# A change to a kernel

A Trainium2 kernel in raw Bass. Each change is traced through the code before it is run; then its result is given, and at the end why.

## The inputs

From the reference program:

~~~python
kernel_name = 'mk_xattn_ffn_d2_seqx_r8_94c3e8'
~~~

The reference program's inputs, by name, type and shape:

~~~text
x: float32 [2, 512, 128]
ctx_1024: float32 [2, 77, 128]
fside_Bx16_0: float32 [2, 16]
L0_xattn_ln1_w: float32 [128]
L0_xattn_ln1_b: float32 [128]
L0_xattn_ln2_w: float32 [128]
L0_xattn_ln2_b: float32 [128]
L0_xattn_Wq: float32 [128, 1024]
L0_xattn_Wkv: float32 [128, 2048]
L0_xattn_Wout: float32 [1024, 128]
L0_ffn_Ws: float32 [128, 8]
L0_ffn_bs: float32 [8]
L0_ffn_W1: float32 [8, 128, 512]
L0_ffn_b1: float32 [8, 512]
L0_ffn_W2: float32 [8, 512, 128]
L0_ffn_b2: float32 [8, 128]
L1_xattn_Wq: float32 [128, 128]
L1_xattn_bq: float32 [128]
L1_xattn_Wk: float32 [128, 128]
L1_xattn_bk: float32 [128]
L1_xattn_Wv: float32 [128, 128]
L1_xattn_bv: float32 [128]
L1_ffn_router_weight: float32 [32, 128]
L1_ffn_router_bias: float32 [32]
L1_ffn_gate_w: float32 [32, 64, 128]
L1_ffn_up_w: float32 [32, 64, 128]
L1_ffn_down_w: float32 [32, 128, 64]
L1_ffn_shared_gate_w: float32 [128, 128]
L1_ffn_shared_up_w: float32 [128, 128]
L1_ffn_shared_down_w: float32 [128, 128]
~~~

## The kernel

This version passes the check below. Parts that the changes do not touch are left out, as marked.

~~~python
from contextlib import ExitStack
import concourse.bass as bass
from concourse import mybir
ALU = mybir.AluOpType
ACT = mybir.ActivationFunctionType
X = mybir.AxisListType.X
F32 = mybir.dt.float32
BF16 = mybir.dt.bfloat16
I32 = mybir.dt.int32
F32R = mybir.dt.float32r
P = 128
B = 2
T = 8
TB = T // B
N = T * P
J = 77
BJ = B * J
H, DH = 16, 64
PAIRS = H // 2
JM, JR = 64, J - 64
RG = 8 * JR
NC = PAIRS + 2
HB = [6, 6, 4]
E0, F0 = 8, 512
FC = F0 // P
CAP = N // E0
SEARCH = 10
NM = 7
E1, I1 = 32, 64
NG, GE = 4, 8
CH = E1 * I1 // P
CHS = CH + 1
LEAD = 6
NHU, NHW = LEAD + 2, 3
EPS = 1e-5
def block_kernel(nc, x, ctx, ctx_t, cols, f_pair, f_head, row, w_kv, wq_t, w_out, w1, w2, b2, l1w, gate, up, down,
                 out):
    es = ExitStack()
    with es:
        def sb(name, shape, dt=F32):
            return es.enter_context(nc.sbuf_tensor(name, shape, dt))
        def sem(name):
            return es.enter_context(nc.semaphore(name))
        ps = es.enter_context(nc.psum_tensor("ps", [P, 8, 512], F32))
        def bank(b, a=0, n=512, p=P):
            return ps[0:p, b, a:a + n]
        def bank16(b):
            return ps[:, b, :].bitcast(BF16)
        xs = sb("xs", [P, T, P])
        z = sb("z", [P, T, P])
        zT = sb("zT", [P, N])
# ... lines 52 to 54 left out
        rstd = sb("rstd", [P, T])
# ... lines 56 to 58 left out
        ones16 = sb("ones16", [P, P], BF16)
        ones_row = sb("ones_row", [1, P])
# ... lines 61 to 66 left out
        earlier = sb("earlier", [P, NG, NG])
# ... lines 68 to 71 left out
        fp = sb("fp", [2, 2 * PAIRS])
# ... lines 73 to 79 left out
        l1q, l1kT, l1vT, rwT = lw[:, 0:P], lw[:, P:2 * P], lw[:, 2 * P:3 * P], lw[:, 3 * P:3 * P + E1]
        rwS = lw[:, 3 * P + E1:3 * P + E1 + E0]
# ... lines 82 to 84 left out
        def part_of(at, size, pattern, dt=F32, **dims):
            return region[:, at:at + size].bitcast(dt).rearrange(pattern, **dims)
# ... lines 87 to 91 left out
        scl = sb("scl", [P, PAIRS, B])
# ... lines 93 to 118 left out
        S = part_of(0, T * E0 * P // 2, "p (t e s) -> p t e s", BF16, t=T, e=E0)
        ST = part_of(T * E0 * P // 2, T * E0 * P // 2, "p (t e s) -> p t e s", BF16, t=T, e=E0)
# ... lines 121 to 128 left out
        c1 = sb("c1", [1, BJ])
        M1 = sb("M1", [P, BJ])
# ... lines 131 to 134 left out
        sc = sb("sc", [P, B, TB, E1])
# ... lines 136 to 148 left out
        W = TB * P
        first = ExitStack()
        with first:
            gs = first.enter_context(nc.sbuf_tensor("gs", [P, CHS * P], F32))
            us = first.enter_context(nc.sbuf_tensor("us", [P, CHS * P], F32))
            vmain = gs[:, 0:PAIRS * B * P].rearrange("p (c b k) -> p c b k", c=PAIRS, b=B)
            vrem = us[:, 0:2 * B * 5 * RG].rearrange("p (q b k) -> p q b k", q=2, b=B)
            M = first.enter_context(nc.sbuf_tensor("M", [P, B, H, J], F32))
            U = first.enter_context(nc.sbuf_tensor("U", [P, B, NC, P], F32))
            kT = first.enter_context(nc.sbuf_tensor("kT", [P, PAIRS, B, J], F32))
            wo = first.enter_context(nc.sbuf_tensor("wo", [P, PAIRS, P], F32))
            M_hi = first.enter_context(nc.sbuf_tensor("M_hi", [P, B, H, J], F32R))
            M_lo = first.enter_context(nc.sbuf_tensor("M_lo", [P, B, H, J], F32R))
            zq_hi = first.enter_context(nc.sbuf_tensor("zq_hi", [P, N], F32R))
            zq_lo = first.enter_context(nc.sbuf_tensor("zq_lo", [P, N], F32R))
# ... lines 164 to 167 left out
        z_hi = sb("z_hi", [P, N], F32R)
        z_lo = sb("z_lo", [P, N], F32R)
        w1s = sb("w1s", [P, E0, F0])
        w2s = sb("w2s", [P, E0, FC, P])
        hu = part_of(0, NHU * W, "p (s q) -> p s q", s=NHU)
        hw = part_of(NHU * W, NHW * W, "p (s q) -> p s q", s=NHW)
        sg = part_of((NHU + NHW) * W, 2 * W, "p (s q) -> p s q", s=2)
        yT = region[:, (NHU + NHW + 2) * W:(NHU + NHW + 3) * W]
        UB = [7, 3, 4, 6]
        ld = {k: sem("ld_" + k) for k in ("x", "ctx", "ctx_t", "cols", "fp", "fh", "row", "wk", "wv", "wq", "wo",
                                          "l1w", "w1", "w2", "b2", "gate", "up", "down")}
        pool_step = sem("pool_step")
        consts_ready = sem("consts_ready")
        moe_consts_ready = sem("moe_consts_ready")
        dve_step = sem("dve_step")
        act_step = sem("act_step")
        ctx_stats = sem("ctx_stats")
        ctx_rstd = sem("ctx_rstd")
        ln_stats = sem("ln_stats")
        ln_rstd = sem("ln_rstd")
        z_ready = sem("z_ready")
        fexp_done = sem("fexp_done")
        zc_ready = sem("zc_ready")
        zcT_done = sem("zcT_done")
        scl_ready = sem("scl_ready")
        xnT_ready = sem("xnT_ready")
        k_done = sem("k_done")
# ... lines 195 to 201 left out
        ks_read = sem("ks_read")
# ... lines 203 to 205 left out
        zT_ready = sem("zT_ready")
# ... lines 207 to 227 left out
        lg_done = sem("lg_done")
# ... lines 229 to 242 left out
        pv_sum = sem("pv_sum")
# ... lines 244 to 255 left out
        zhi_ready = sem("zhi_ready")
# ... lines 257 to 266 left out
        sig_ready = sem("sig_ready")
# ... lines 268 to 283 left out
        def _(sp):
            sp.dma_start(c_nat[:], ctx.rearrange("b j d -> j b d")).then_inc(ld["ctx"], 16)
            sp.dma_start(cl[:], cols).then_inc(ld["cols"], 16)
            sp.dma_start(wqT[:], wq_t.rearrange("(c p) d -> p c d", p=P)).then_inc(ld["wq"], 16)
            sp.dma_start(wv[:], w_kv[:, H * DH:2 * H * DH]).then_inc(ld["wv"], 16)
            sp.dma_start(fh[:], f_head).then_inc(ld["fh"], 16)
            sp.dma_start(wo[:], w_out.rearrange("(c p) d -> p c d", p=P)).then_inc(ld["wo"], 16)
            sp.dma_start(rw[:], row.broadcast_to([P, E0 + P + E1])).then_inc(ld["row"], 16)
            sp.wait_ge(crp_ready, 1)
            for part in range(3):
                sp.dma_start(crow[part:part + 1, :, :, :], crp[:, part, :, :]).then_inc(crow_ready, 16)
            sp.dma_start(cT[:], ctx_t).then_inc(ld["ctx_t"], 16)
            sp.dma_start(lw[:], l1w).then_inc(ld["l1w"], 16)
            sp.dma_start(b2s[:].rearrange("p e d -> p (e d)"), b2.broadcast_to([P, E0 * P])).then_inc(ld["b2"], 16)
            sp.wait_ge(u_done, 5)
            sp.dma_start(gs[:], gate).then_inc(ld["gate"], 16)
            sp.dma_start(us[:], up).then_inc(ld["up"], 16)
            sp.dma_start(dn[:], down).then_inc(ld["down"], 16)
            sp.wait_ge(s_done, 2 * T)
            sp.wait_ge(pv_done, T)
            sp.dma_start(w1s[:], w1.rearrange("p (e f) -> p e f", e=E0)).then_inc(ld["w1"], 16)
            sp.dma_start(w2s[:], w2.rearrange("p (e c d) -> p e c d", e=E0, c=FC)).then_inc(ld["w2"], 16)
            for b in range(B):
                sp.wait_ge(yo_ready, b + 1)
                sp.dma_start(out[b].rearrange("(t p) d -> p t d", p=P), xs[:, TB * b:TB * b + TB, :])\
                  .then_inc(stored, 16)
            sp.wait_ge(stored, 16 * B)
        @block.gpsimd
        def _(pool):
            steps = [0]
            def link(ins):
                steps[0] += 1
                ins.then_inc(pool_step, 1)
                pool.wait_ge(pool_step, steps[0])
# ... lines 318 to 327 left out
            g.memset(ones_row[:], 1.0)
            g.memset(ones16[:], 1.0).then_inc(consts_ready, 1)
            pool.wait_ge(ctx_stats, 1)
            link(g.tensor_scalar(rstdc[:], mvc[:, :, 1], EPS, None, ALU.add))
# ... lines 332 to 334 left out
            def ln(a, b, count):
                pool.wait_ge(ln_stats, count)
                link(g.tensor_scalar(veps[:, a:b], mv[:, a:b, 1], EPS, None, ALU.add))
                return g.tensor_tensor(rstd[:, a:b], veps[:, a:b], neghalf[:, a:b], ALU.pow)
            pool.wait_ge(ln_stats, 1)
            link(g.tensor_scalar(veps[:], mv[:, :, 1], 1.0 + EPS, EPS * EPS, ALU.mult, ALU.add))
            g.tensor_tensor(rstd[:], veps[:], neghalf[:], ALU.pow).then_inc(ln_rstd, 1)
            pool.wait_ge(ks_read, 1)
            for part in range(2):
                link(g.tensor_copy(crp[:, part], cr[:, part]))
# ... lines 345 to 358 left out
            def low_parts(b):
                pool.wait_ge(mhi_ready, b + 1)
                g.tensor_tensor(M_lo[:, b], M[:, b], M_hi[:, b].bitcast(F32), ALU.subtract).then_inc(mlo_ready, 1)
                pool.wait_ge(zqhi_ready, b + 1)
                r = slice(512 * b, 512 * b + 512)
                g.tensor_tensor(zq_lo[:, r], zT[:, r], zq_hi[:, r].bitcast(F32), ALU.subtract).then_inc(zqlo_ready, 1)
            low_parts(0)
            for i in range(T):
# ... lines 367 to 378 left out
                if i == T - 2:
                    ln(0, TB, 2).then_inc(ln_rstd, 1)
            ln(TB, T, 3).then_inc(ln_rstd, 1)
            pool.wait_ge(z_ready, 2 * T)
            for part in range(2):
# ... lines 384 to 398 left out
            for part in range(3):
                e = esel[part * E1:(part + 1) * E1, :]
                link(g.affine_select(out=e, in_=e, compare_op=ALU.is_ge, fill=0.0, base=0,
                                     pattern=[[1, CH * P]], channel_multiplier=-I1))
# ... lines 403 to 405 left out
            for k in range(2):
                for b in range(B):
                    ln(TB * b, TB * b + TB, 4 + 2 * k + b).then_inc(ln_rstd, 1)
            for b in range(B):
                pool.wait_ge(zhi_ready, b + 1)
                r = slice(512 * b, 512 * b + 512)
                g.tensor_tensor(z_lo[:, r], zT[:, r], z_hi[:, r].bitcast(F32), ALU.subtract).then_inc(zlo_ready, 1)
        @block.scalar
        def _(act):
            a = nc.scalar
            act.dma_start(wk[:], w_kv[:, 0:H * DH]).then_inc(ld["wk"], 16)
            act.dma_start(xs[:], x).then_inc(ld["x"], 16)
            act.dma_start(fp[:], f_pair).then_inc(ld["fp"], 16)
            act.wait_ge(consts_ready, 1)
            a.activation(ident16[:], ident[:], ACT.Copy).then_inc(ident16_ready, 1)
            for k in range(3):
                act.wait_ge(m_done, 2 * k + 1)
                nh = min(3, 8 - 3 * k)
                for b in range(B):
                    src = bank(3 + k, 0, nh * BJ).rearrange("p (h b j) -> p h b j", h=nh, b=B)
                    ins = a.activation(M[:, b, 6 * k:6 * k + 2 * nh:2, :], src[:, :, b, :], ACT.Copy)
                ins.then_inc(m_even, 1)
            act.wait_ge(ld["cols"], 16)
            for half in range(2):
                act.wait_ge(zT_done, half + 1)
                a.activation(zT[:, 512 * half:512 * half + 512], bank(7 if half == 0 else 2), ACT.Identity,
                             bias=cl[:, 3:4], scale=cl[:, 2:3]).then_inc(zT_ready, 1)
            def high_parts(b):
                if b == 0:
                    act.wait_ge(m_even, 3)
                    act.wait_ge(m_odd, 3)
                    act.wait_ge(zT_ready, 2)
                a.activation(M_hi[:, b], M[:, b], ACT.Copy).then_inc(mhi_ready, 1)
                a.activation(zq_hi[:, 512 * b:512 * b + 512], zT[:, 512 * b:512 * b + 512], ACT.Copy)\
                 .then_inc(zqhi_ready, 1)
            high_parts(0)
            act.wait_ge(vzero, 1)
            for k in range(4):
                act.wait_ge(vrem_ready, k + 1)
                for h2 in range(2):
                    r = slice(DH * h2, DH * h2 + DH)
# ... lines 447 to 449 left out
            def u_copy(k):
                b, half = divmod(k, 2)
                act.wait_ge(u_done, k + 1)
                a.activation(U[:, b, 4 * half:4 * half + 4, :],
                             bank(UB[k]).rearrange("p (c d) -> p c d", c=4), ACT.Copy).then_inc(u_main, 1)
            def exps(i):
                s = i % 2
                act.wait_ge(sub_done, 2 * i + 1)
                a.activation(pe_[:, s, 0:12, :], pe_[:, s, 0:12, :], ACT.Exp).then_inc(exp_done, 1)
                act.wait_ge(sub_done, 2 * i + 2)
                a.activation(pe_[:, s, 12:16, :], pe_[:, s, 12:16, :], ACT.Exp).then_inc(exp_done, 1)
            def evac(i):
                s = i % 2
                if i >= 2:
                    act.wait_ge(pv_done, i - 1)
                for k in range(3):
                    act.wait_ge(t_done, 3 * i + k + 1)
                    if k < 2:
                        a.activation(pT[:, s, 4 * k:4 * k + 4, :], bank(3 + k).rearrange("p (c q) -> p c q", c=4),
                                     ACT.Copy).then_inc(pT_ready, 1)
                    else:
                        a.activation(pT[0:RG, s, 8:10, :],
                                     bank(5, 0, 256, RG).rearrange("p (c q) -> p c q", c=2),
                                     ACT.Copy).then_inc(pT_ready, 1)
            def zcopy(half, k):
                act.wait_ge(zT_done, 2 * k + half + 1)
                a.activation(zT[:, 512 * half:512 * half + 512], bank(half), ACT.Copy).then_inc(zT_ready, 1)
            u_copy(0)
            exps(0)
# ... lines 479 to 488 left out
            zcopy(1, 1)
            act.wait_ge(lgs_ready, 1)
            a.activation(lg[:], lg[:], ACT.Exp).then_inc(lge_ready, 1)
            for t in range(T):
                act.wait_ge(st_done, t + 1)
                a.activation(ST[:, t].rearrange("p e s -> p (e s)"), bank16(3 + t % 2), ACT.Copy)\
                 .then_inc(ST_ready, 1)
            act.wait_ge(gather_done, 1)
            for half in range(2):
                a.activation(xin[:, 4 * half:4 * half + 4, :], bank(half).rearrange("p (e s) -> p e s", e=4),
                             ACT.Copy).then_inc(xin_ready, 1)
            for e in range(E0):
                act.wait_ge(h_done, e + 1)
                if e >= 2:
                    act.wait_ge(y_done, e - 1)
                for f in range(FC):
                    ins = a.activation(hg[:, e % 2, f, :], bank(5 + e % 2, P * f, P), ACT.Gelu_apprx_tanh,
# ... lines 506 to 509 left out
            for b in range(B):
                act.wait_ge(p1s_ready, b + 1)
                a.activation(p1[:, b], p1[:, b], ACT.Exp).then_inc(p1_ready, 1)
            for b in range(B):
                act.wait_ge(p1T_done, b + 1)
                a.activation(p1T[:, b], bank(3 + 3 * b, 0, TB * P, J), ACT.Copy).then_inc(p1T_ready, 1)
            for b in range(B):
                zcopy(b, 3)
                a.activation(z_hi[:, 512 * b:512 * b + 512], bank(b), ACT.Copy).then_inc(zhi_ready, 1)
            for b in range(B):
                act.wait_ge(rl_done, b + 1)
                a.activation(sc[:, b], bank(7, TB * E1 * b, TB * E1).rearrange("p (t e) -> p t e", t=TB), ACT.Sigmoid)\
                 .then_inc(sig_ready, 1)
            def weights_copy(b):
                act.wait_ge(wt_done, b + 1)
                a.activation(wT[:, 512 * b:512 * b + 512], bank16(7)[0:3 * E1, 512:1024], ACT.Copy)\
                 .then_inc(wT_ready, 1)
            for n in range(B * CHS):
                if n in (LEAD, CHS):
                    weights_copy(int(n == CHS))
                act.wait_ge(g_done, n + 1)
                if n >= 2:
                    act.wait_ge(hu_ready, n - 1)
                a.activation(sg[:, n % 2, :], bank(n % 2), ACT.Silu).then_inc(sg_ready, 1)
        @block.tensor
        def _(pe):
            mm = nc.tensor.matmul
            tr = nc.tensor.transpose
            pe.wait_ge(consts_ready, 1)
            pe.wait_ge(ld["fp"], 16)
            mm(bank(7, 0, 16), pair_sel[:], fp[:], start=True, stop=True).then_inc(fexp_done, 1)
            pe.wait_ge(zc_ready, 1)
            pe.wait_ge(scl_ready, 1)
            for b in range(B):
                ins = tr(bank(7, 64 + J * b, J), zc[:, b, :], ident[0:J, 0:J])
            ins.then_inc(zcT_done, 1)
            pe.wait_ge(xnT_ready, 1)
            pe.wait_ge(ld["wk"], 16)
            for k in range(3):
                for c in range(3 * k, min(3 * k + 3, PAIRS)):
                    ins = mm(bank(k, BJ * (c - 3 * k), BJ), wk[:, P * c:P * c + P], xnT[:], start=True, stop=True)
                ins.then_inc(k_done, 1)
            pe.wait_ge(wks_ready, 1)
            mm(bank(7, 0, BJ, H), wks[:], xnT[:], start=True, stop=True).then_inc(ks_done, 1)
            def trans_half(half, b, count):
                pe.wait_ge(z_ready, count)
                for t in range(4):
                    ins = tr(bank(b, P * t, P), z[:, 4 * half + t, :], ident[:])
                ins.then_inc(zT_done, 1)
            pe.wait_ge(ld["wq"], 16)
            for k in range(3):
                pe.wait_ge(kT_ready, k + 1)
                for h2 in range(2):
                    r = slice(DH * h2, DH * h2 + DH)
                    for c in range(3 * k, min(3 * k + 3, PAIRS)):
                        ins = mm(bank(3 + k if h2 == 0 else [6, 0, 1][k], BJ * (c - 3 * k), BJ), wqT[r, c, :],
                                 kT[r, c].rearrange("p b j -> p (b j)"), start=True, stop=True)
                    ins.then_inc(m_done, 1)
                if k == 1:
                    pe.wait_ge(ks_read, 1)
                    trans_half(0, 7, 4)
            trans_half(1, 2, 8)
            pe.wait_ge(ld["wv"], 16)
            for k in range(4):
                if k < 3:
                    pe.wait_ge(m_even, k + 1)
                else:
                    pe.wait_ge(m_odd, 1)
                for c in range(2 * k, 2 * k + 2):
                    ins = mm(bank(3 + k, BJ * (c - 2 * k), BJ), wv[:, P * c:P * c + P], xnT[:], start=True, stop=True)
                ins.then_inc(v_done, 1)
            def u_mains():
                pe.wait_ge(ld["wo"], 16)
                pe.wait_ge(vmain_ready, 4)
                pe.wait_ge(vrem_ready, 4)
                for k in range(4):
                    b, half = divmod(k, 2)
                    for c in range(4):
                        p = 4 * half + c
                        ins = mm(bank(UB[k], P * c, P), vmain[:, p, b, :], wo[:, p, :], start=True, stop=True)
                    ins.then_inc(u_done, 1)
            def u_rems():
                for b in range(B):
                    for q in range(2):
                        for c in range(4):
                            ins = mm(bank(5, P * (2 * b + q), P, RG), vrem[:, q, b, RG * c:RG * c + RG],
                                     wo[:, 4 * q + c, :], start=(c == 0), stop=(c == 3))
                ins.then_inc(u_done, 1)
            def scores(i):
                b = i // TB
                if i == 0:
                    pe.wait_ge(m_even, 3)
                    pe.wait_ge(m_odd, 3)
                    pe.wait_ge(zT_ready, 2)
                    pe.wait_ge(crow_ready, 16 * 3)
                if i == 2 or i == TB:
# ... lines 606 to 624 left out
            def turn(i):
                s = i % 2
                pe.wait_ge(nrm_done, i + 1)
                if i == 0:
                    pe.wait_ge(u_main, 4)
                    pe.wait_ge(u_rem, 1)
                else:
                    pe.wait_ge(pT_ready, 3 * i)
                for k in range(3):
                    for c in range(4 * k, min(4 * k + 4, NC)):
                        if c < PAIRS:
                            ins = tr(bank(3 + k, P * (c % 4), P), pn[:, s, P * c:P * c + P], ident[:])
                        else:
                            q = c - PAIRS
                            ins = tr(bank(5, P * q, P, RG), pn[:, s, H * JM + RG * q:H * JM + RG * q + RG], ident[:])
                    ins.then_inc(t_done, 1)
            def attend(i):
                s, b = i % 2, i // TB
                if i >= 2:
                    pe.wait_ge(x1_ready, i - 1)
                for c in range(NC):
                    if c % 4 == 0:
                        pe.wait_ge(pT_ready, 3 * i + c // 4 + 1)
                    r = P if c < PAIRS else RG
                    ins = mm(bank(6 + s, 0, P), pT[0:r, s, c, :], U[0:r, b, c, :], start=(c == 0), stop=(c == NC - 1))
                ins.then_inc(pv_done, 1)
# ... lines 651 to 653 left out
            u_rems()
            for i in range(2, T + 2):
                if i < T:
                    scores(i)
                if i == T + 1:
                    pe.wait_ge(sub_done, 2 * T)
                    trans_half(0, 0, T + 4)
                turn(i - 2)
                attend(i - 2)
            pe.wait_ge(ld["l1w"], 16)
            pe.wait_ge(ld["ctx_t"], 16)
            mm(bank(3, 0, BJ), l1kT, cT[:], start=True, stop=True).then_inc(l1k_done, 1)
            for b in range(B):
                ins = mm(bank(4, P * b, P, J), cT[:, J * b:J * b + J], l1vT, start=True, stop=True)
            ins.then_inc(l1v_done, 1)
            pe.wait_ge(l1k_ready, 1)
            mm(bank(5, 0, BJ), l1q, k1T[:], start=True, stop=True)
            mm(bank(5, 256, BJ, 1), cl[:, 4:5], k1T[:], start=True, stop=True).then_inc(l1m_done, 1)
            trans_half(1, 1, T + 8)
            pe.wait_ge(zT_ready, 4)
            for t in range(T):
                ins = mm(bank(2, E0 * t, E0), zT[:, P * t:P * t + P], rwS, start=True, stop=True)
            ins.then_inc(lg_done, 1)
            for k in range(SEARCH):
                pe.wait_ge(cmp_ready, k + 1)
                for t in range(T):
                    ins = mm(bank(7, 0, NM * E0), ones16[:], cmp[:, :, t, :], start=(t == 0), stop=(t == T - 1))
                ins.then_inc(cnt_done, 1)
            pe.wait_ge(ge_ready, 1)
            rank = bank(6, 0, 2 * T * E0).rearrange("p (g t e) -> p g t e", g=2, t=T)
            mm(rank, tri16[:], ge[:], start=True, stop=False, skip_group_check=True)
            for k in range(T - 1):
                for w in range(2):
                    mm(rank[:, w, k + 1:T, :], ones16[:],
                       ge[:, w, k, :].unsqueeze(1).broadcast_to([P, T - 1 - k, E0]),
                       start=False, stop=(k == T - 2), skip_group_check=True)
            for t in range(T):
                ins = mm(bank(7, 64, E0), ones16[:], ge[:, 0, t, :], start=(t == 0), stop=(t == T - 1))
            ins.then_inc(rank_done, 1)
            pe.wait_ge(zp_ready, 1)
            pe.wait_ge(prp_ready, 1)
            pe.wait_ge(ident16_ready, 1)
            for t in range(T):
                pe.wait_ge(S_ready, t + 1)
                for half in range(2):
                    for part in range(3):
                        ins = mm(bank(half), zp[:, part, t, :],
                                 S[:, t, 4 * half:4 * half + 4, :].rearrange("p e s -> p (e s)"),
                                 start=(t == 0 and part == 0), stop=(t == T - 1 and part == 2))
                for e in range(E0):
                    ins = mm(bank(2, 3 * e, 3), S[:, t, e, :], prp[:, t, e, :], start=(t == 0 and e == 0),
                             stop=(t == T - 1), skip_group_check=True)
                if t == T - 1:
                    ins.then_inc(gather_done, 1)
# ... lines 708 to 712 left out
            def expert_h(e):
                if e == 0:
                    pe.wait_ge(ld["w1"], 16)
                pe.wait_ge(xin_ready, e // 4 + 1)
                if e >= 2:
                    pe.wait_ge(hg_ready, e - 1)
                for f in range(FC):
                    ins = mm(bank(5 + e % 2, P * f, P), w1s[:, e, P * f:P * f + P], xin[:, e, :], start=True, stop=True)
                ins.then_inc(h_done, 1)
            def expert_y(e):
                if e == 0:
                    pe.wait_ge(ld["w2"], 16)
                pe.wait_ge(hg_ready, e + 1)
                if e >= 1:
                    pe.wait_ge(yp_ready, e)
                for f in range(FC):
                    ins = mm(bank(7, 128, P), hg[:, e % 2, f, :], w2s[:, e, f, :], start=(f == 0), stop=(f == FC - 1))
                ins.then_inc(y_done, 1)
            def scatter(e):
                pe.wait_ge(yp_ready, e + 1)
                if e == 0:
                    pe.wait_ge(ST_ready, T)
                for t in range(T):
                    for part in range(3):
                        ins = mm(bank(3 + t // 4, P * (t % 4), P), ST[:, t, e, :], yp[:, e % 2, part, :],
                                 start=(e == 0 and part == 0 and t % 4 == 0), stop=(e == E0 - 1),
                                 skip_group_check=True)
                    if t % 4 == 3:
                        ins.then_inc(sc_done, 1)
            expert_h(0)
            for e in range(E0):
                if e + 1 < E0:
                    expert_h(e + 1)
                expert_y(e)
                if e > 0:
                    scatter(e - 1)
            scatter(E0 - 1)
            pe.wait_ge(l1m_ready, 1)
            pe.wait_ge(l1v_ready, 1)
            pe.wait_ge(x2_ready, 1)
            for b in range(B):
                trans_half(b, b, 2 * T + 4 * b + 4)
            for b in range(B):
                pe.wait_ge(zT_ready, 5 + b)
                for t in range(TB):
                    mm(bank(2 + 2 * b, J * t, J), zT[:, P * (TB * b + t):P * (TB * b + t) + P], M1[:, J * b:J * b + J],
                       start=True, stop=False)
                    ins = mm(bank(2 + 2 * b, J * t, J), ones_row[:], c1[:, J * b:J * b + J], start=False, stop=True)
                ins.then_inc(s1_done, 1)
            for b in range(B):
                pe.wait_ge(p1_ready, b + 1)
                for t in range(TB):
                    ins = tr(bank(3 + 3 * b, P * t, P, J), p1[:, b, t, :], ident[:])
                ins.then_inc(p1T_done, 1)
            for b in range(B):
                pe.wait_ge(p1T_ready, b + 1)
                for t in range(TB):
                    ins = mm(bank(5 + 2 * b, P * t, P), p1T[:, b, P * t:P * t + P], v1[:, b, :], start=True, stop=True)
                ins.then_inc(pv1_done, 1)
            for b in range(B):
                trans_half(b, b, 3 * T + 4 * b + 4)
            pe.wait_ge(zT_ready, 8)
            pe.wait_ge(gate_split, 2)
            pe.wait_ge(ld["down"], 16)
            pe.wait_ge(esel_ready, 3)
            for b in range(B):
                if b == 1:
                    pe.wait_ge(sig_ready, 1)
                for t in range(TB):
                    q = TB * b + t
                    ins = mm(bank(7, E1 * q, E1), zT[:, P * q:P * q + P], rwT, start=True, stop=True)
                ins.then_inc(rl_done, 1)
            pe.wait_ge(sig_ready, 2)
            def weights(b):
                pe.wait_ge(wp_ready, b + 1)
                for t in range(TB):
                    ins = tr(bank16(7)[0:3 * E1, 512 + P * t:512 + P * t + P],
                             wp[:, t].rearrange("p a e -> p (a e)"), ident16[:])
                ins.then_inc(wt_done, 1)
            def by_parts(to, hi, lo, c, b):
                w, r = slice(P * c, P * c + P), slice(512 * b, 512 * b + 512)
                mm(to, hi[:, w], z_hi[:, r], start=True, stop=False)
                mm(to, hi[:, w], z_lo[:, r], start=False, stop=False)
                return mm(to, lo[:, w], z_hi[:, r], start=False, stop=True)
            def gate_up(n):
                b, c = divmod(n, CHS)
                if c == 0:
                    pe.wait_ge(zhi_ready, b + 1)
                    pe.wait_ge(zlo_ready, b + 1)
                if n >= 2:
                    pe.wait_ge(sg_ready, n - 1)
                by_parts(bank(n % 2), gate_hi, gate_lo, c, b).then_inc(g_done, 1)
                if n >= 2:
                    pe.wait_ge(hu_ready, n - 1)
                by_parts(bank(2 + n % 2), up_hi, up_lo, c, b).then_inc(u1_done, 1)
            def spread(n):
                b, c = divmod(n, CHS)
                if c == CH:
                    return
                m = CH * b + c
                if m >= 2:
                    pe.wait_ge(hw_ready, m - 1)
                pe.wait_ge(wT_ready, b + 1)
                mm(bank(4 + m % 2), esel[:, P * c:P * c + P], wT[:, 512 * b:512 * b + 512], start=True, stop=True)\
                    .then_inc(wb_done, 1)
            def down_mm(n):
                b, c = divmod(n, CHS)
                if c < CH:
                    pe.wait_ge(hw_ready, CH * b + c + 1)
                    rhs = hw[:, (CH * b + c) % NHW, :]
                else:
                    pe.wait_ge(hu_ready, n + 1)
                    rhs = hu[:, n % NHU, :]
                if c == 0 and b == 1:
                    pe.wait_ge(yT_ready, 1)
                mm(bank(6), dn[:, P * c:P * c + P], rhs, start=(c == 0), stop=(c == CH)).then_inc(dn_done, 1)
            def turn_back(b):
                pe.wait_ge(yT_ready, b + 1)
                pe.wait_ge(wT_ready, 2)
                for t in range(TB):
                    ins = tr(bank(7, P * t, P), yT[:, P * t:P * t + P], ident[:])
                ins.then_inc(yt_done, 1)
# ... lines 835 to 849 left out
        def _(dve):
            v = nc.vector
            steps = [0]
            def link(ins):
                steps[0] += 1
                ins.then_inc(dve_step, 1)
                dve.wait_ge(dve_step, steps[0])
            def stats(t0, t1):
                for t in range(t0, t1):
                    ins = v.bn_stats(st[:, t, :], xs[:, t, :])
                link(ins)
                for t in range(t0, t1):
                    ins = v.bn_aggr(mv[:, t, :], st[:, t, :])
                return ins
            def norm(t0, t1, r):
                for t in range(t0, t1):
                    v.tensor_scalar(z[:, t, :], xs[:, t, :], mv[:, t, 0:1], r[:, t:t + 1], ALU.subtract, ALU.mult)\
                     .then_inc(z_ready, 1)
            dve.wait_ge(ld["ctx"], 16)
# ... lines 869 to 871 left out
            for b in range(B):
                ins = v.bn_aggr(mvc[:, b, :], stc[:, b, :])
            ins.then_inc(ctx_stats, 1)
            dve.wait_ge(ctx_rstd, 1)
            dve.wait_ge(ctx_stats, 1)
            for b in range(B):
                ins = v.tensor_scalar(zc[:, b, :], c_nat[:, b, :], mvc[:, b, 0:1], rstdc[:, b:b + 1], ALU.subtract,
                                      ALU.mult)
            ins.then_inc(zc_ready, 1)
            dve.wait_ge(ld["x"], 16)
            stats(0, T).then_inc(ln_stats, 1)
            dve.wait_ge(fexp_done, 1)
            v.tensor_scalar(scl[:], bank(7, 0, 16).rearrange("p (c b) -> p c b", b=B), 1.0, DH ** -0.5, ALU.add,
                            ALU.mult).then_inc(scl_ready, 1)
            dve.wait_ge(ld["cols"], 16)
            dve.wait_ge(zcT_done, 1)
            v.tensor_scalar(xnT[:], bank(7, 64, BJ), cl[:, 0:1], cl[:, 1:2], ALU.mult, ALU.add).then_inc(xnT_ready, 1)
            dve.wait_ge(ld["wk"], 16)
            v.tensor_reduce(wks[:], wk[:].rearrange("p (h d) -> p h d", h=H), X, ALU.add).then_inc(wks_ready, 1)
            dve.wait_ge(scl_ready, 1)
            for k in range(3):
                dve.wait_ge(k_done, k + 1)
                c0, c1_ = 3 * k, min(3 * k + 3, PAIRS)
                v.tensor_tensor(kT[:, c0:c1_], bank(k, 0, BJ * (c1_ - c0)).rearrange("p (c b j) -> p c b j", b=B, j=J),
                                scl[:, c0:c1_, :].unsqueeze(3).broadcast_to([P, c1_ - c0, B, J]), ALU.mult)\
                 .then_inc(kT_ready, 1)
                if k == 1:
                    dve.wait_ge(ln_rstd, 1)
                    norm(0, TB, rstd)
            dve.wait_ge(ks_done, 1)
            dve.wait_ge(ld["fh"], 16)
            for b in range(B):
                ins = v.tensor_scalar(cr[:, 0, b, :], bank(7, J * b, J, H), fh[:, b:b + 1], DH ** -0.5, ALU.mult,
                                      ALU.mult)
            ins.then_inc(ks_read, 1)
            norm(TB, T, rstd)
            for k in range(3):
                dve.wait_ge(m_done, 2 * k + 2)
                nh = min(3, 8 - 3 * k)
                for b in range(B):
                    src = bank([6, 0, 1][k], 0, nh * BJ).rearrange("p (h b j) -> p h b j", h=nh, b=B)
                    ins = v.tensor_copy(M[:, b, 6 * k + 1:6 * k + 2 * nh:2, :], src[:, :, b, :])
                ins.then_inc(m_odd, 1)
            dve.wait_ge(vzero, 1)
            for k in range(4):
                dve.wait_ge(v_done, k + 1)
                for h2 in range(2):
                    r = slice(DH * h2, DH * h2 + DH)
                    src = ps[r, 3 + k, 0:2 * BJ].rearrange("p (c b j) -> p c b j", c=2, b=B)
                    for c in range(2):
                        pp = (2 * k + c) % 4
                        at = RG * pp + 2 * JR * pp + JR * h2
                        ins = v.tensor_copy(vrem[r, k // 2, :, at:at + JR], src[:, c, :, JM:J])
                ins.then_inc(vrem_ready, 1)
            SG = [(0, 12), (12, 16)]
            def sbank(g):
                if g == 0:
                    return ps[:, 0:2, 0:6 * J].rearrange("p k (h j) -> p k h j", j=J)
                return ps[:, 2:3, 0:4 * J].rearrange("p k (h j) -> p k h j", j=J)
            def submax(i):
                s = i % 2
                for g, (a, b) in enumerate(SG):
                    dve.wait_ge(s_done, 2 * i + g + 1)
                    k = 2 - g
                    link(v.tensor_reduce(mx1[:, s, a:b].rearrange("p (k h) -> p k h", k=k), sbank(g), X, ALU.max))
                    if i >= 2:
                        dve.wait_ge(nrm_done, i - 1)
                    h = (b - a) // k
                    v.tensor_tensor(pe_[:, s, a:b, :].rearrange("p (k h) j -> p k h j", k=k), sbank(g),
                                    mx1[:, s, a:b].rearrange("p (k h) -> p k h", k=k).unsqueeze(3)
                                    .broadcast_to([P, k, h, J]), ALU.subtract).then_inc(sub_done, 1)
            def sums(i):
                s = i % 2
                dve.wait_ge(exp_done, 2 * i + 2)
                link(v.tensor_reduce(sm1[:, s, :], pe_[:, s], X, ALU.add))
                v.reciprocal(rc1[:, s, :], sm1[:, s, :]).then_inc(rc_ready, 1)
            def resid(i):
                dve.wait_ge(pv_done, i + 1)
                v.tensor_tensor(xs[:, i, :], xs[:, i, :], bank(6 + i % 2, 0, P), ALU.add).then_inc(x1_ready, 1)
                if i > 0:
                    dve.wait_ge(x1_ready, i)
                    ins = v.bn_stats(st[:, i - 1, :], xs[:, i - 1, :])
                    if i == TB:
                        link(ins)
            def aggregate(t0, t1):
                for t in range(t0, t1):
                    ins = v.bn_aggr(mv[:, t, :], st[:, t, :])
                ins.then_inc(ln_stats, 1)
            for i in range(T + 3):
                if 1 <= i <= T:
# ... lines 962 to 972 left out
                if i == T:
                    dve.wait_ge(ln_rstd, 2)
                    dve.wait_ge(ln_stats, 2)
                    norm(0, TB, rstd)
            dve.wait_ge(x1_ready, T)
# ... lines 978 to 983 left out
            v.tensor_tensor(v1[:], bank(4, 0, 2 * P, J).rearrange("p (b d) -> p b d", b=B),
                            bv_b[0:J].unsqueeze(1).broadcast_to([J, B, P]), ALU.add).then_inc(l1v_ready, 1)
            dve.wait_ge(l1m_done, 1)
            v.tensor_copy(c1[:], bank(5, 256, BJ, 1))
            v.tensor_copy(M1[:], bank(5, 0, BJ)).then_inc(l1m_ready, 1)
            dve.wait_ge(ln_rstd, 3)
            norm(TB, T, rstd)
            dve.wait_ge(moe_consts_ready, 1)
# ... lines 992 to 994 left out
            link(v.memset(best[:], 0.0))
            dve.wait_ge(lg_done, 1)
            bt = lambda a: a.unsqueeze(2).broadcast_to([P, T, E0])
            link(v.tensor_tensor(lg[:], bank(2, 0, T * E0).rearrange("p (t e) -> p t e", t=T),
# ... lines 999 to 1003 left out
            link(v.reciprocal(sm8[:, 2, :], sm8[:, 1, :]))
            v.tensor_tensor(pr[:], lg[:], bt(sm8[:, 2, :]), ALU.mult).then_inc(pr_ready, 1)
            dve.wait_ge(pr_ready, 1)
            for k in range(SEARCH):
# ... lines 1008 to 1037 left out
            v.tensor_reduce(pv[:], bank(2, 0, 3 * E0).rearrange("p (e a) -> p e a", a=3), X, ALU.add)\
             .then_inc(pv_sum, 1)
            dve.wait_ge(pv_sum, 1)
            dve.wait_ge(ld["b2"], 16)
            for e in range(E0):
# ... lines 1043 to 1052 left out
            for b in range(B):
                dve.wait_ge(sc_done, 2 * (E0 - 1) + b + 1)
                link(v.tensor_tensor(xs[:, TB * b:TB * b + TB, :], xs[:, TB * b:TB * b + TB, :],
                                     bank(3 + b).rearrange("p (t d) -> p t d", t=TB), ALU.add))
                stats(TB * b, TB * b + TB).then_inc(ln_stats, 1)
            v.memset(sm4[:], 0.0).then_inc(x2_ready, 1)
            for b in range(B):
                dve.wait_ge(ln_rstd, 4 + b)
                norm(TB * b, TB * b + TB, rstd)
            dve.wait_ge(x2_ready, 1)
# ... lines 1063 to 1072 left out
            for b in range(B):
# ... lines 1074 to 1080 left out
                dve.wait_ge(x3_ready, b + 1)
                stats(TB * b, TB * b + TB).then_inc(ln_stats, 1)
            for b in range(B):
                dve.wait_ge(ln_rstd, 6 + b)
                norm(TB * b, TB * b + TB, rstd)
            by_group = sf[:].rearrange("p t (g k) -> p (t g) k", g=NG)
            def route_groups(b):
                dve.wait_ge(sig_ready, b + 1)
                link(v.tensor_tensor(sf[:], sc[:, b], rb_b.unsqueeze(1).broadcast_to([P, TB, E1]), ALU.add))
                hi4 = a4[:, 0].rearrange("p t g k -> p (t g) k")
# ... lines 1091 to 1104 left out
            def route_mask(b):
                mine = a1[:, 0].unsqueeze(3).broadcast_to([P, TB, NG, NG])
                other = a1[:, 0].unsqueeze(2).broadcast_to([P, TB, NG, NG])
                v.tensor_tensor(gg[:, 0], other, mine, ALU.is_gt)
                link(v.tensor_tensor(gg[:, 1], other, mine, ALU.is_equal))
                link(v.tensor_tensor(gg[:, 1], gg[:, 1], earlier[:].unsqueeze(1).broadcast_to([P, TB, NG, NG]),
                                     ALU.mult))
                link(v.tensor_tensor(gg[:, 0], gg[:, 0], gg[:, 1], ALU.add))
                link(v.tensor_reduce(gm[:, 0], gg[:, 0], X, ALU.add))
                link(v.tensor_scalar(gm[:, 1], gm[:, 0], 2.0, None, ALU.is_lt))
                link(v.tensor_tensor(by_group, by_group, gm[:, 1].rearrange("p t g -> p (t g)").unsqueeze(2)
                                     .broadcast_to([P, TB * NG, GE]), ALU.mult))
# ... lines 1117 to 1144 left out
            def mul_up(n):
                dve.wait_ge(sg_ready, n + 1)
                dve.wait_ge(u1_done, n + 1)
                if n >= NHU and (n - NHU) % CHS == CH:
                    dve.wait_ge(dn_done, n - NHU + 1)
                v.tensor_tensor(hu[:, n % NHU, :], sg[:, n % 2, :], bank(2 + n % 2), ALU.mult).then_inc(hu_ready, 1)
            def mul_w(n):
                b, c = divmod(n, CHS)
                if c == CH:
                    return
                m = CH * b + c
                dve.wait_ge(hu_ready, n + 1)
                dve.wait_ge(wb_done, m + 1)
                if m >= NHW:
                    dve.wait_ge(dn_done, n - NHW + 1)
                v.tensor_tensor(hw[:, m % NHW, :], hu[:, n % NHU, :], bank(4 + m % 2), ALU.mult).then_inc(hw_ready, 1)
            def add_out(b):
                dve.wait_ge(yt_done, b + 1)
                v.tensor_tensor(xs[:, TB * b:TB * b + TB, :], xs[:, TB * b:TB * b + TB, :],
                                bank(7).rearrange("p (t d) -> p t d", t=TB), ALU.add).then_inc(yo_ready, 1)
            ROUTE = [route_groups, route_mask, route_top, route_weights]
# ... lines 1166 to 1183 left out
def kernel(**inputs):
# ... lines 1185 to 1215 left out
    for name, a in per.items():
        a = np.ascontiguousarray(a)
        arrays[f"in_{name}_dram"] = a
        args.append(nc.dram_tensor(f"in_{name}_dram", a.shape, mb.dt.from_np(a.dtype), kind="ExternalInput").ap())
    args.append(nc.dram_tensor("out_0_dram", (B, TB * P, P), F32, kind="ExternalOutput").ap())
# ... lines 1221 to 1224 left out
~~~

## The check

Each version is built for the chip and then run in the instruction-level simulator with its race detector on. The run must end, and the outputs must be finite and agree with the reference within bounds. A version can fail by a data race, a semaphore race, a deadlock, NaN or inf, wrong values, a read of memory that it has not written, or a refusal by the build. The simulator fills memory that was never written with NaN and refuses most reads of bytes that still belong to an earlier tile.

## Change 1, to the kernel above

~~~diff
--- before.py
+++ after.py
@@ -174,6 +174,7 @@
         sg = part_of((NHU + NHW) * W, 2 * W, "p (s q) -> p s q", s=2)
         yT = region[:, (NHU + NHW + 2) * W:(NHU + NHW + 3) * W]
         UB = [7, 3, 4, 6]
+        WARM = [12, 4, 8, 4, 12, 8, 18, 8, 3, 18]
         ld = {k: sem("ld_" + k) for k in ("x", "ctx", "ctx_t", "cols", "fp", "fh", "row", "wk", "wv", "wq", "wo",
                                           "l1w", "w1", "w2", "b2", "gate", "up", "down")}
         pool_step = sem("pool_step")
@@ -414,8 +415,8 @@
         def _(act):
             a = nc.scalar
             act.dma_start(wk[:], w_kv[:, 0:H * DH]).then_inc(ld["wk"], 16)
+            act.dma_start(fp[:], f_pair).then_inc(ld["fp"], 16)
             act.dma_start(xs[:], x).then_inc(ld["x"], 16)
-            act.dma_start(fp[:], f_pair).then_inc(ld["fp"], 16)
             act.wait_ge(consts_ready, 1)
             a.activation(ident16[:], ident[:], ACT.Copy).then_inc(ident16_ready, 1)
             for k in range(3):
@@ -518,7 +519,7 @@
                 a.activation(z_hi[:, 512 * b:512 * b + 512], bank(b), ACT.Copy).then_inc(zhi_ready, 1)
             for b in range(B):
                 act.wait_ge(rl_done, b + 1)
-                a.activation(sc[:, b], bank(7, TB * E1 * b, TB * E1).rearrange("p (t e) -> p t e", t=TB), ACT.Sigmoid)\
+                a.activation(sc[:, b], bank(7 - 2 * b, 0, TB * E1).rearrange("p (t e) -> p t e", t=TB), ACT.Sigmoid)\
                  .then_inc(sig_ready, 1)
             def weights_copy(b):
                 act.wait_ge(wt_done, b + 1)
@@ -535,11 +536,14 @@
         def _(pe):
             mm = nc.tensor.matmul
             tr = nc.tensor.transpose
+            def keep_clock(n, b):
+                for _ in range(n):
+                    mm(bank(b), ones16[:], ones16[:].unsqueeze(1).broadcast_to([P, 4, P]), start=True, stop=True)
             pe.wait_ge(consts_ready, 1)
+            keep_clock(WARM[0], 6)
             pe.wait_ge(ld["fp"], 16)
             mm(bank(7, 0, 16), pair_sel[:], fp[:], start=True, stop=True).then_inc(fexp_done, 1)
             pe.wait_ge(zc_ready, 1)
-            pe.wait_ge(scl_ready, 1)
             for b in range(B):
                 ins = tr(bank(7, 64 + J * b, J), zc[:, b, :], ident[0:J, 0:J])
             ins.then_inc(zcT_done, 1)
@@ -550,6 +554,7 @@
                     ins = mm(bank(k, BJ * (c - 3 * k), BJ), wk[:, P * c:P * c + P], xnT[:], start=True, stop=True)
                 ins.then_inc(k_done, 1)
             pe.wait_ge(wks_ready, 1)
+            pe.wait_ge(scl_ready, 1)
             mm(bank(7, 0, BJ, H), wks[:], xnT[:], start=True, stop=True).then_inc(ks_done, 1)
             def trans_half(half, b, count):
                 pe.wait_ge(z_ready, count)
@@ -565,10 +570,6 @@
                         ins = mm(bank(3 + k if h2 == 0 else [6, 0, 1][k], BJ * (c - 3 * k), BJ), wqT[r, c, :],
                                  kT[r, c].rearrange("p b j -> p (b j)"), start=True, stop=True)
                     ins.then_inc(m_done, 1)
-                if k == 1:
-                    pe.wait_ge(ks_read, 1)
-                    trans_half(0, 7, 4)
-            trans_half(1, 2, 8)
             pe.wait_ge(ld["wv"], 16)
             for k in range(4):
                 if k < 3:
@@ -578,6 +579,9 @@
                 for c in range(2 * k, 2 * k + 2):
                     ins = mm(bank(3 + k, BJ * (c - 2 * k), BJ), wv[:, P * c:P * c + P], xnT[:], start=True, stop=True)
                 ins.then_inc(v_done, 1)
+            pe.wait_ge(ks_read, 1)
+            trans_half(0, 7, 4)
+            trans_half(1, 2, 8)
             def u_mains():
                 pe.wait_ge(ld["wo"], 16)
                 pe.wait_ge(vmain_ready, 4)
@@ -660,7 +664,13 @@
                     trans_half(0, 0, T + 4)
                 turn(i - 2)
                 attend(i - 2)
+            def logits(half):
+                pe.wait_ge(zT_ready, 3 + half)
+                for t in range(TB * half, TB * half + TB):
+                    ins = mm(bank(2, E0 * t, E0), zT[:, P * t:P * t + P], rwS, start=True, stop=True)
+                return ins
             pe.wait_ge(ld["l1w"], 16)
+            logits(0)
             pe.wait_ge(ld["ctx_t"], 16)
             mm(bank(3, 0, BJ), l1kT, cT[:], start=True, stop=True).then_inc(l1k_done, 1)
             for b in range(B):
@@ -670,15 +680,15 @@
             mm(bank(5, 0, BJ), l1q, k1T[:], start=True, stop=True)
             mm(bank(5, 256, BJ, 1), cl[:, 4:5], k1T[:], start=True, stop=True).then_inc(l1m_done, 1)
             trans_half(1, 1, T + 8)
-            pe.wait_ge(zT_ready, 4)
-            for t in range(T):
-                ins = mm(bank(2, E0 * t, E0), zT[:, P * t:P * t + P], rwS, start=True, stop=True)
-            ins.then_inc(lg_done, 1)
+            keep_clock(WARM[1], 6)
+            logits(1).then_inc(lg_done, 1)
+            keep_clock(WARM[2], 6)
             for k in range(SEARCH):
                 pe.wait_ge(cmp_ready, k + 1)
                 for t in range(T):
                     ins = mm(bank(7, 0, NM * E0), ones16[:], cmp[:, :, t, :], start=(t == 0), stop=(t == T - 1))
                 ins.then_inc(cnt_done, 1)
+                keep_clock(WARM[3], 6)
             pe.wait_ge(ge_ready, 1)
             rank = bank(6, 0, 2 * T * E0).rearrange("p (g t e) -> p g t e", g=2, t=T)
             mm(rank, tri16[:], ge[:], start=True, stop=False, skip_group_check=True)
@@ -690,6 +700,7 @@
             for t in range(T):
                 ins = mm(bank(7, 64, E0), ones16[:], ge[:, 0, t, :], start=(t == 0), stop=(t == T - 1))
             ins.then_inc(rank_done, 1)
+            keep_clock(WARM[4], 3)
             pe.wait_ge(zp_ready, 1)
             pe.wait_ge(prp_ready, 1)
             pe.wait_ge(ident16_ready, 1)
@@ -739,6 +750,7 @@
                                  skip_group_check=True)
                     if t % 4 == 3:
                         ins.then_inc(sc_done, 1)
+            keep_clock(WARM[5], 5)
             expert_h(0)
             for e in range(E0):
                 if e + 1 < E0:
@@ -749,26 +761,33 @@
             scatter(E0 - 1)
             pe.wait_ge(l1m_ready, 1)
             pe.wait_ge(l1v_ready, 1)
+            pe.wait_ge(pv_sum, 1)
+            keep_clock(WARM[6], 7)
             pe.wait_ge(x2_ready, 1)
             for b in range(B):
                 trans_half(b, b, 2 * T + 4 * b + 4)
+                mm(bank(2 + 2 * b, 0, TB * J).rearrange("p (t j) -> p t j", t=TB), ones_row[:],
+                   c1[:, J * b:J * b + J].unsqueeze(1).broadcast_to([1, TB, J]), start=True, stop=False,
+                   skip_group_check=True)
             for b in range(B):
                 pe.wait_ge(zT_ready, 5 + b)
                 for t in range(TB):
-                    mm(bank(2 + 2 * b, J * t, J), zT[:, P * (TB * b + t):P * (TB * b + t) + P], M1[:, J * b:J * b + J],
-                       start=True, stop=False)
-                    ins = mm(bank(2 + 2 * b, J * t, J), ones_row[:], c1[:, J * b:J * b + J], start=False, stop=True)
+                    ins = mm(bank(2 + 2 * b, J * t, J), zT[:, P * (TB * b + t):P * (TB * b + t) + P],
+                             M1[:, J * b:J * b + J], start=False, stop=(t == TB - 1), skip_group_check=True)
                 ins.then_inc(s1_done, 1)
+            keep_clock(WARM[7], 7)
             for b in range(B):
                 pe.wait_ge(p1_ready, b + 1)
                 for t in range(TB):
                     ins = tr(bank(3 + 3 * b, P * t, P, J), p1[:, b, t, :], ident[:])
                 ins.then_inc(p1T_done, 1)
+            keep_clock(WARM[8], 7)
             for b in range(B):
                 pe.wait_ge(p1T_ready, b + 1)
                 for t in range(TB):
                     ins = mm(bank(5 + 2 * b, P * t, P), p1T[:, b, P * t:P * t + P], v1[:, b, :], start=True, stop=True)
                 ins.then_inc(pv1_done, 1)
+            keep_clock(WARM[9], 2)
             for b in range(B):
                 trans_half(b, b, 3 * T + 4 * b + 4)
             pe.wait_ge(zT_ready, 8)
@@ -776,14 +795,12 @@
             pe.wait_ge(ld["down"], 16)
             pe.wait_ge(esel_ready, 3)
             for b in range(B):
-                if b == 1:
-                    pe.wait_ge(sig_ready, 1)
                 for t in range(TB):
                     q = TB * b + t
-                    ins = mm(bank(7, E1 * q, E1), zT[:, P * q:P * q + P], rwT, start=True, stop=True)
+                    ins = mm(bank(7 - 2 * b, E1 * t, E1), zT[:, P * q:P * q + P], rwT, start=True, stop=True)
                 ins.then_inc(rl_done, 1)
-            pe.wait_ge(sig_ready, 2)
             def weights(b):
+                pe.wait_ge(sig_ready, 2)
                 pe.wait_ge(wp_ready, b + 1)
                 for t in range(TB):
                     ins = tr(bank16(7)[0:3 * E1, 512 + P * t:512 + P * t + P],
@@ -797,7 +814,7 @@
             def gate_up(n):
                 b, c = divmod(n, CHS)
                 if c == 0:
-                    pe.wait_ge(zhi_ready, b + 1)
+                    pe.wait_ge(zhi_ready, B)
                     pe.wait_ge(zlo_ready, b + 1)
                 if n >= 2:
                     pe.wait_ge(sg_ready, n - 1)
@@ -878,16 +895,14 @@
                 ins = v.tensor_scalar(zc[:, b, :], c_nat[:, b, :], mvc[:, b, 0:1], rstdc[:, b:b + 1], ALU.subtract,
                                       ALU.mult)
             ins.then_inc(zc_ready, 1)
-            dve.wait_ge(ld["x"], 16)
-            stats(0, T).then_inc(ln_stats, 1)
-            dve.wait_ge(fexp_done, 1)
-            v.tensor_scalar(scl[:], bank(7, 0, 16).rearrange("p (c b) -> p c b", b=B), 1.0, DH ** -0.5, ALU.add,
-                            ALU.mult).then_inc(scl_ready, 1)
             dve.wait_ge(ld["cols"], 16)
             dve.wait_ge(zcT_done, 1)
             v.tensor_scalar(xnT[:], bank(7, 64, BJ), cl[:, 0:1], cl[:, 1:2], ALU.mult, ALU.add).then_inc(xnT_ready, 1)
             dve.wait_ge(ld["wk"], 16)
             v.tensor_reduce(wks[:], wk[:].rearrange("p (h d) -> p h d", h=H), X, ALU.add).then_inc(wks_ready, 1)
+            dve.wait_ge(fexp_done, 1)
+            v.tensor_scalar(scl[:], bank(7, 0, 16).rearrange("p (c b) -> p c b", b=B), 1.0, DH ** -0.5, ALU.add,
+                            ALU.mult).then_inc(scl_ready, 1)
             dve.wait_ge(scl_ready, 1)
             for k in range(3):
                 dve.wait_ge(k_done, k + 1)
@@ -895,16 +910,14 @@
                 v.tensor_tensor(kT[:, c0:c1_], bank(k, 0, BJ * (c1_ - c0)).rearrange("p (c b j) -> p c b j", b=B, j=J),
                                 scl[:, c0:c1_, :].unsqueeze(3).broadcast_to([P, c1_ - c0, B, J]), ALU.mult)\
                  .then_inc(kT_ready, 1)
-                if k == 1:
-                    dve.wait_ge(ln_rstd, 1)
-                    norm(0, TB, rstd)
             dve.wait_ge(ks_done, 1)
             dve.wait_ge(ld["fh"], 16)
             for b in range(B):
                 ins = v.tensor_scalar(cr[:, 0, b, :], bank(7, J * b, J, H), fh[:, b:b + 1], DH ** -0.5, ALU.mult,
                                       ALU.mult)
             ins.then_inc(ks_read, 1)
-            norm(TB, T, rstd)
+            dve.wait_ge(ld["x"], 16)
+            stats(0, T).then_inc(ln_stats, 1)
             for k in range(3):
                 dve.wait_ge(m_done, 2 * k + 2)
                 nh = min(3, 8 - 3 * k)
@@ -912,6 +925,8 @@
                     src = bank([6, 0, 1][k], 0, nh * BJ).rearrange("p (h b j) -> p h b j", h=nh, b=B)
                     ins = v.tensor_copy(M[:, b, 6 * k + 1:6 * k + 2 * nh:2, :], src[:, :, b, :])
                 ins.then_inc(m_odd, 1)
+            dve.wait_ge(ln_rstd, 1)
+            norm(0, T, rstd)
             dve.wait_ge(vzero, 1)
             for k in range(4):
                 dve.wait_ge(v_done, k + 1)
~~~

### Trace

1. Hunks in order.
- WARM is a new list of ten integers.
- The ACT queue issues `fp` before `xs`.
- The sigmoid for b=1 reads bank 5 instead of bank 7.
- `keep_clock` writes dummy bf16 matmuls of 512 columns. WARM[0] goes to bank 6.
- The PE wait on `scl_ready` moves from before the zc transposes to before the `wks` matmul.
- `trans_half(0,7,4)` and `trans_half(1,2,8)` move behind the four V groups.
- Router logits split into two halves in bank 2, the first before l1k.
- Warm writes: [1] to [3] in bank 6, [4] in 3, [5] in 5, [6] to [8] in 7, [9] in 2. A `pv_sum` wait is added.
- The layer-1 bias matmul becomes one 308-column start=True write per b in banks 2 and 4.
- Second router: b=1 goes to bank 5, the `sig_ready` 1 wait is dropped, the `sig_ready` 2 wait moves into `weights`, and `gate_up` waits for `zhi_ready` at B.
- DVE: `scl` moves behind `wks`, stats of xs behind `ks_read`, and one `norm(0,T)` behind the odd M copies.

2. Operands of `keep_clock`. The stationary is [128,128] bf16 and the moving operand is [128,4,128] with a stride-0 dim, 512 elements into 512 fp32 columns, which is one full bank. Is a flat output with a 3-D moving operand legal? The existing `mm(bank(7, 0, NM * E0), ones16[:], cmp[:, :, t, :])` has that form, and `ge[...].unsqueeze(1).broadcast_to` is a broadcast moving operand. The ones16 memset itself carries `consts_ready`, which PE waits for first.

3. Start, bank 7. PE writes columns 0:16 (fexp), then transposes into 64:218 without waiting for DVE. Can DVE read bank 7 while PE writes it? DVE reads xnT after `zcT_done` 1 and reads `scl` later still. PE meanwhile writes banks 0, 1, 2 only. The next PE write of bank 7 is the `wks` matmul, behind `wks_ready` and `scl_ready`. Start flags clear bits, not data, by the Trainium skill's PSUM page, so columns 0:16 survive the transposes. Closed.

4. Is there a cycle at the start? DVE order: zc, xnT, wks, scl, kT 0..2, cr (`ks_read`), stats (`ln_stats` 1), M odd, wait `ln_rstd` 1, norm (z_ready 1..8), wait `vzero`. Pool waits `ln_stats` 1 and then `ks_read` 1; both are produced before DVE waits on Pool. PE: the k groups, ks, six M groups (kT_ready 1..3), V groups (m_even 1..3, m_odd 1), then ks_read, z_ready 4 and z_ready 8. ACT does its even copies before it waits for `zT_done`. The unsplit norm needs only `ln_rstd` 1, and Pool computes `rstd` for all T there. No cycle. The mv written by stats reaches norm through ln_stats, Pool, ln_rstd.

5. Banks of that stretch. V group k=0,1,2 writes bank 3,4,5 after m_even k+1, that is after ACT copied the same bank. V group 3 writes bank 6 after m_odd 1, after DVE read bank 6. Transposes use bank 7 (cr has read it, `ks_read`) and bank 2 (kT_ready 3 waited). Could `u_mains` overwrite bank 7 before ACT copies zT? It waits `vmain_ready` 4; ACT's V copies stand after its zT copies and `high_parts(0)`, so the engine's FIFO queue covers it. The printed part of scores(0) waits zT_ready 2, which covers bank 2. The warm writes to bank 6 precede all of this on PE.

6. `logits(0)` waits zT_ready 3. Increments 1 and 2 come from the early copies, and the third is the half-0 copy after zT_done 3. The call of `zcopy(0,1)` is among lines not printed (479 to 488), so its exact place is not seen; PE has already issued trans_half(0,0,T+4), turn and attend of i=7. Bank 2 was last read by submax; `sub_done` 2T was waited. The columns are 0:32, then 32:64 by `logits(1)` at zT_ready 4. The second half's start clears only bits, and no group is open. `l1w` is waited before. The next write of zT's first half needs zT_done 5, later on PE.

7. Warm writes in bank 6 (WARM[1..3]). Is attend(6) in bank 6 read? trans_half(1,1,16) waits z_ready 16, produced after DVE's `wait_ge(x1_ready, T)`. Closed. `rank` begins with a start=True matmul over all 128 columns it uses, so values of 128.0 left by the warm writes cannot enter the sums.

8. WARM[4] in bank 3: the l1k result was read before `l1k_ready`, waited earlier. WARM[5] in bank 5: the M1 and c1 copies precede the DVE norm giving z_ready 16. The ST transposes go to bank16 3 and 4, expert_h to 5 and 6, all later or on other banks; the five lines 708 to 712 are not printed.

9. WARM[6] in bank 7: the last y group at 128:256 was read before `yp_ready` 8, waited in scatter(7). Count and rank reads of bank 7 are earlier on DVE. `pv_sum` covers the bank 2 read.

10. Layer-1 scores. For b=0, start=True writes bank 2 columns 0:308 with c1 over four tiles; b=1 does so in bank 4. Was the scatter result in bank 4 read? `x2_ready` follows both xs additions. Next, four start=False matmuls at 0, 77, 154 and 231 accumulate onto set bits; no other start touches bank 2 or 4 in between (transposes use 0 and 1). Each tile gets c1 once plus z·M1. Stop falls on t=3 only, with `skip_group_check`; `rank` likewise leaves its first tile outside the last stopping write. c1 is [1,154], and its slice broadcasts to [1,4,77], matching ones_row's K=1.

11. WARM[7], [8] in bank 7: nothing reads it until pv1 for b=1 rewrites it with start=True. WARM[9] in bank 2: scores b=0 were consumed before `p1_ready` 1, which PE waited; that DVE reader is unprinted, but its result feeds the exp.

12. Second router. The pv1 results in 5 and 7 were added before the norm behind zT_ready 8. q=0..3 goes to bank 7 columns 0:256 in steps of 64 (TB=4, width 4·32=128 corrected: E1=32, so columns 0:128). ACT reads `bank(7,0,128)` after rl_done 1, while PE writes bank 5 columns 0:128: different banks, so the dropped wait is not needed. Writer and reader agree on 7-2b.

13. With `sig_ready` 2 no longer waited up front, what may start early? gate_up(0) writes banks 0 and 2, gate_up(1) banks 1 and 3. ACT reads bank 1 for z_hi half 1; `zhi_ready` ≥ 2 at n=0 closes that. Bank 3 was copied before p1T_ready. `spread` m=1 writes bank 5: it waits wT_ready 1, from weights_copy(0), which ACT runs after both sigmoids. `weights` writes bank 7 behind `sig_ready` 2.

14. Weighing. No fault appears in the printed lines. The riskiest new access is spread's write of bank 5 against the moved sigmoid read, closed by `pe.wait_ge(wT_ready, b + 1)` and `sig_ready` 2; next is gate_up(1) in bank 1, closed by `zhi_ready` at B. The small residue is the unprinted place of zcopy(0,1). The forecast is a pass.

Verdict before the run: it passes the check (chance of passing: 90 in 100).

### Result

The version passed the check.

## Why change 1 passed

A near version failed with a data race:

~~~text
PsumBankConflict: PSUM bank conflict (core 0): PE WRITE(ps) and the earlier Activation READ(ps) both use PSUM bank 1, partitions 0-31, and nothing orders them: the earlier instruction is Activation instruction #123 and engine PE is only synchronized with Activation instructions through #122.
Prior Instruction I-470 : ACT Activation out=[dt.float32r@z_hi_set+512:[[1024, 128], [1, 512]]] in=[dt.float32@ps_set+512:[[4096, 128], [1, 512]], 0, 1, 0] func=ActivationFunctionType.Copy  update:S[zhi_ready]++1
[cut]
~~~

From that version to this one:

~~~diff
--- before.py
+++ after.py
@@ -815,5 +815,5 @@
                 b, c = divmod(n, CHS)
                 if c == 0:
-                    pe.wait_ge(zhi_ready, b + 1)
+                    pe.wait_ge(zhi_ready, B)
                     pe.wait_ge(zlo_ready, b + 1)
                 if n >= 2:
~~~

The easiest place to break is PSUM bank 1 when the gate and up phase begins. ACT reads it twice for b=1: `zcopy(b, 3)`, then the copy into `z_hi` that increments `zhi_ready` to 2. `gate_up(1)` writes the same bank through `bank(n % 2)`. Its n is 1, so c is 1 and it makes no `zhi_ready` wait of its own; `n >= 2` is false too. `zT_ready` 8 covers only the first of the two reads.

Before the change, `pe.wait_ge(sig_ready, 2)` stood ahead of this phase. Both sigmoids follow both `z_hi` copies on ACT's in-order queue, so that wait covered the second read. The change moves it into `weights`, and `pe.wait_ge(zhi_ready, B)` at n=0 now takes over.

The near version has `b + 1` there, which is 1 at n=0. Its message names the ACT read `ps_set+512` (bank 1) into `z_hi_set+512`, updating `zhi_ready`, with PE synchronized only through #122 while the read is #123. The PE write is not printed; it is likely the first matmul of `gate_up(1)`.

The rule is in the message: a PE write and an ACT read in one bank and partition group need an order. The PSUM page of the Trainium skill says such an overlap raises an error on trn2. Neither version has been run on a chip (not run).

The trace in hindsight. The forecast was right. Step 13 decided it: `zhi_ready` of at least 2 at n=0 closes bank 1, and the near run confirms that line is needed. Step 4 has one false statement: "both are produced before DVE waits on Pool". DVE waits `ctx_rstd` 1 earlier, likely a Pool increment, but Pool needs only `ctx_stats` 1 for it in the printed lines, so no cycle follows. Step 3 is loosely worded: before the transposes PE does wait for DVE's `zc_ready` 1, only no longer for the `scl` read of bank 7, and DVE writes `xnT` from bank 7 rather than reading it; its conclusion stands. Step 12's "steps of 64" is corrected there to 32, 128 columns in all. Step 5's V copies, step 6's place of `zcopy(0,1)`, and the readers behind `l1k_ready` (step 8), `yp_ready` (step 9) and `p1_ready` (step 11) rested on left-out lines. The pass settles these doubts for the simulator only. Step 14 ranked the bank 1 write second, behind bank 5.

To carry over. When a PE wait is moved later, list every ACT read that it covered through ACT's queue order, and check that a remaining wait reaches the last read of each bank PE writes next, including by a second loop trip that has no wait of its own.
